# A change to a kernel

A Trainium2 kernel in raw Bass. Each change is traced through the code before it is run; then its result is given, and at the end why.

## The kernel

This version passes the check below. Parts that the changes do not touch are left out, as marked.

~~~python
from contextlib import ExitStack
import numpy as np
import concourse.bass as bass
from concourse import mybir
from concourse.alu_op_type import AluOpType as ALU
FP32 = mybir.dt.float32
BF16 = mybir.dt.bfloat16
I32 = mybir.dt.int32
ACT = mybir.ActivationFunctionType
AX = mybir.AxisListType
EPS_MSG = 1e-07
LN_EPS = 1e-05
# ... lines 13 to 18 left out
class Shapes:
    def __init__(self, nodes, edges, layers):
        self.N, self.E, self.L = nodes, edges, layers
# ... lines 22 to 33 left out
        self.ND = -(-nodes // 128)
        self.NN = 128 * self.ND
        assert self.ND == len(OVER) == len(EDGES) == 2 * self.pairs - 1
        singles = 25
        self.groups = [(b, 1) for b in range(singles)]
        self.groups += [(b, 2) for b in range(singles, self.ND, 2)]
        self.singles = singles
        self.G = len(self.groups)
        assert sum(n for _, n in self.groups) == self.ND
        self.V = OVER
        self.K = EDGES
        self.S = [self.G + v for v in self.V]
        self.SP = max(self.S)
# ... lines 47 to 51 left out
        self.TC = -(-self.ET // 127)
        self.CH = 128 * self.TC
        self.NC = -(-edges // 512)
        self.SB = -(-self.ET // 16)
        self.clear = 7
        self.cleared = [min(int((128 * t + 128 + SLACK) * nodes / edges + 1), self.NN - 1)
# ... lines 58 to 67 left out
for _n, _w in (("ident", 128), ("iota", 128), ("be", 128), ("prow", 1), ("prow2", 1),
# ... lines 69 to 89 left out
def scratch(nc, S, T):
    def dram(name, shape, dt=FP32):
        T[name] = nc.dram_tensor(name, shape, dt, kind="Internal").ap()
    dram("tbl", [2 * S.RP, 64])
    dram("slotd", [128 * S.CH, 1], I32)
    dram("ovd", [128 * S.CH, 1])
# ... lines 96 to 100 left out
def build(nc, S, T):
    PE, VE, AE, GP, SP = nc.tensor, nc.vector, nc.scalar, nc.gpsimd, nc.sync
    ND, G = S.ND, S.G
    top = ExitStack()
    def sb(name, shape, dt=FP32, ctx=None):
        return (ctx or top).enter_context(nc.sbuf_tensor(name, shape, dt))
    with top:
# ... lines 108 to 110 left out
        pe_s, ve_s, ae_s = (next(names) for _ in range(3))
        ld_s = [next(names) for _ in range(8)]
        st_s = [next(names) for _ in range(8)]
        pk_s, io_s, x_s, e_s, o_s = (next(names) for _ in range(5))
        gq_s = [next(names) for _ in range(16)]
        fl_s = [next(names) for _ in range(7)]
        def fresh():
            return Count(pe_s), Count(ve_s), Count(ae_s)
        def clear_all():
            nc.all_engine_barrier()
            GP.dma_reset(range(gq_s[0].num, gq_s[-1].num + 1))
            GP.sem_clear(range(sems[0].num, sems[-1].num + 1))
            nc.all_engine_barrier()
        def vwait(value):
            VE.wait_ge(ve_s, value)
        def awaits(engine, *tokens):
            for token in tokens:
                engine.wait_ge(*token)
        bank = [top.enter_context(nc.psum_tensor(f"bank{i}", [128, 512], FP32)) for i in range(8)]
# ... lines 130 to 132 left out
        ident, iota, be, prow, prow2, base, full, iota1, we = (
            kept[n] for n in ("ident", "iota", "be", "prow", "prow2", "base", "full", "iota1", "we"))
# ... lines 135 to 138 left out
        tgi = sb("tgi", [128, S.TC, 128], I32)
        srt = sb("srt_t", [128, ND, 4])
        flag = sb("flag", [128, 1], I32)
# ... lines 142 to 148 left out
        nwi = sb("nwi", [128, 4, 2], I32)
        def rsqrt_steps(V, v, y, f, g, i, w):
            vwait(w)
            k = V(VE.tensor_scalar(i, v.bitcast(I32), 1, None, ALU.logical_shift_right))
            V(VE.tensor_scalar(f, v, -0.5, None, ALU.mult))
            yield
            vwait(k)
            k = V(VE.tensor_scalar(y.bitcast(I32), i, -1, RSQRT_SEED, ALU.mult, ALU.add))
            yield
            for _ in range(3):
                vwait(k)
                if v.shape[-1] == 2:
                    for c in (0, 1):
                        k = V(VE.scalar_tensor_tensor(g[:, c:c + 1], y[:, c:c + 1],
                                                      f[:, c:c + 1], y[:, c:c + 1],
                                                      ALU.mult, ALU.mult))
                else:
                    k = V(VE.tensor_tensor(g, y, y, ALU.mult))
                    vwait(k)
                    k = V(VE.tensor_tensor(g, g, f, ALU.mult))
                yield
                vwait(k)
                k = V(VE.scalar_tensor_tensor(y, g, 1.5, y, ALU.add, ALU.mult))
                yield
            return k
        def straight(steps):
            while True:
                try:
                    next(steps)
                except StopIteration as e:
                    return e.value
        def norm(V, src, width, out):
# ... lines 181 to 188 left out
            q = V(VE.tensor_scalar(nwf[:, 0, :], mv[:, :, 1], LN_EPS, None, ALU.add))
            yield
            q = yield from rsqrt_steps(V, nwf[:, 0, :], nwf[:, 1, :], nwf[:, 2, :],
                                       nwf[:, 3, :], nwi[:, 0, :], q)
            vwait(q)
            for s in (0, 1):
                q = V(VE.tensor_scalar(out[:, s, 0:width], src[:, s, 0:width], mv[:, s, 0:1],
                                       nwf[:, 1, s:s + 1], ALU.subtract, ALU.mult))
            yield
            return q
        def encoder(P, A, ctx, tag, span, before, may_write):
            lo, hi = span
            ea = sb("ea_" + tag, [128, 3, 1024], FP32, ctx)
            es = sb("es_" + tag, [128, 4, 16, 64], FP32, ctx)
            ea_l = [Landed(s) for s in st_s[0:3]]
            es_l = [Landed(s) for s in gq_s[0:4]]
# ... lines 205 to 212 stand in the diff
            for b in range(lo, hi):
                if b + 2 < hi:
                    load(b + 2)
                awaits(PE, ea_at[b])
                if b - lo >= 2:
                    PE.wait_ge(ae_s, k_ev[b - 2])
                else:
                    awaits(PE, *before)
                for q in range(8):
                    k = PE.matmul(
                        bank[2 * (b % 2) + q // 4][:, 128 * (q % 4):128 * (q % 4) + 128],
                        ea[:, b % 3, 128 * q:128 * q + 128], we, start=True, stop=True)
                k_enc[b] = P(k)
                AE.wait_ge(pe_s, k_enc[b])
                if b - lo >= 4:
                    awaits(AE, es_at[b - 4])
                for q in (0, 1):
                    k_ev[b] = A(AE.copy(es[:, b % 4, 8 * q:8 * q + 8, :].rearrange(
                        "p t f -> p (t f)"), bank[2 * (b % 2) + q][:, :]))
                GP.wait_ge(ae_s, k_ev[b])
                for i in range(16):
                    t = 16 * b + i
                    if t < S.ET:
                        awaits(GP, *may_write(t))
                        n = min(128, S.E - 128 * t)
                        es_at[b] = es_l[b % 4](GP.indirect_dma_start(
                            T["ecell"], bass.IndirectOffsetOnAxis(
                                ap=tgi[0:n, t % S.TC, t // S.TC:t // S.TC + 1], axis=0),
                            es[0:n, b % 4, i, :], None))
                yield
            return [es_at[b] for b in range(max(lo, hi - 4), hi)]
        def prepare():
            P, V, A = fresh()
            W = S.CH + 128
            with ExitStack() as pc:
                cst = sb("cst", [128, CONST_COLS - KEEP_COLS], FP32, pc)
                c = {n: cst[:, a - KEEP_COLS:b - KEEP_COLS] for n, (a, b) in CONST.items()
                     if a >= KEEP_COLS}
                dc = sb("dc", [128, W], I32, pc)
                sc = sb("sc", [128, W], I32, pc)
                sh = sb("sh", [128, W], I32, pc)
                cell = sb("cell", [128, W], FP32, pc)
                key = sb("key", [128, 2, W], BF16, pc)
# ... lines 256 to 262 stand in the diff
                clr = sb("clr", [128, 32 * S.SP], FP32, pc)
                tin = sb("tin", [128, S.L], FP32, pc)
# ... lines 265 to 271 stand in the diff
                n2 = 2 * S.pairs
                mu = sb("mu", [128, 4, n2], FP32, pc)
                mui = sb("mui", [128, n2], I32, pc)
                one = sb("one", [128, 128], FP32, pc)
                oneb = sb("oneb", [128, 128], BF16, pc)
                lowb = sb("lowb", [128, 128], BF16, pc)
                nb = sb("nb", [128, 128], FP32, pc)
                zrow = sb("zrow", [1, 160], FP32, pc)
                nod = sb("nod", [128, 8, ND + 1], FP32, pc)
                ni = sb("ni", [128, 3, ND], I32, pc)
                node4 = sb("node4", [128, ND, 4], FP32, pc)
                bad = sb("bad", [128, 8], FP32, pc)
                tot = sb("tot", [128, 2], FP32, pc)
                tmp = sb("tmp", [128, ND], FP32, pc)
                ext = sb("ext", [128, 1], FP32, pc)
# ... lines 287 to 289 left out
                z_l, w_l = Landed(st_s[5]), Landed(st_s[6])
                fl_l = [Landed(s) for s in fl_s]
                dl = T["dl2"].tensor
                got_d = d_l(SP.dma_start(dc[:, :], bass.AP(dl, 0, [[S.CH, 128], [1, W]])))
                got_m = m_l(SP.dma_start(smp[:, :], bass.AP(T["smp"].tensor, 0,
                                                            [[0, 128], [1, S.NC]])))
                got_s = s_l(SP.dma_start(sc[:, :], bass.AP(T["sl2"].tensor, 0,
                                                           [[S.CH, 128], [1, W]])))
                c_l(AE.dma_start(keep[:, :], T["cst"][:, 0:KEEP_COLS]))
                got_c = c_l(AE.dma_start(cst[:, :], T["cst"][:, KEEP_COLS:CONST_COLS]))
                got_x = x_l(AE.dma_start(xt[:, :], T["xt2"]))
# ... lines 301 to 311 stand in the diff
                V(VE.memset(zrow[:, :], 0.0))
                PE.wait_ge(ve_s, k_one)
                for _ in range(24):
# ... lines 315 to 337 stand in the diff
                    if i >= 2:
                        PE.wait_ge(ae_s, k_q[i - 2])
                    k = P(PE.matmul(bank[i % 2][:, 0:w], c["cen"], xt[:, c0:c0 + w],
# ... lines 341 to 355 stand in the diff
                awaits(VE, got_m, got_c)
                k_junk = {}
                for d in range(ND):
                    if d >= 3:
                        vwait(k_junk[d - 3])
                    k = k_junk[d] = V(VE.tensor_scalar(junk[:, d % 3, 0:S.NC], smp[:, :], nodes[:, d:d + 1], -1.0,
                                           ALU.is_lt, ALU.add, accum_out=cf[:, d:d + 1]))
# ... lines 363 to 366 left out
                GP.wait_ge(ve_s, k)
                row_at, k_row = {}, {}
                def fetch_rows(d):
                    if d >= 4:
                        GP.wait_ge(ve_s, k_row[d - 4])
                    row_at[d] = rw_l[d % 4](GP.indirect_dma_start(
                        rw[:, d % 4, :], None, T["dch"],
                        bass.IndirectOffsetOnAxis(ap=ni[:, 0, d:d + 1], axis=0)))
                def count_rows(d):
                    awaits(VE, row_at[d])
                    if d >= 3:
                        vwait(k_row[d - 3])
                    k_row[d] = V(VE.tensor_scalar(junk[:, d % 3, :], rw[:, d % 4, :], nodes[:, d:d + 1],
                                                  0.0, ALU.is_lt, ALU.add,
                                                  accum_out=rl[:, d:d + 1]))
                    if d + 4 < ND:
# ... lines 383 to 406 stand in the diff
                k_zo = V(VE.tensor_tensor(zo[:, :, :], zs[:, :, :], nb[:, None, :].broadcast_to(
                    [128, S.pairs, 128]), ALU.add))
                k_zz = V(VE.tensor_tensor(zs[:, :, :], zs[:, :, :], c["bn"][:, None, :]
                                          .broadcast_to([128, S.pairs, 128]), ALU.add))
                SP.wait_ge(ve_s, k_zz)
                for j0, s in ((0, 0), (1, 1)):
                    lo, hi = (0, S.NP) if s == 0 else (S.NP, S.NN)
# ... lines 414 to 420 left out
                for j0, s in ((0, 0), (1, 1)):
                    n, at = S.pairs - j0, S.pairs * s
                    left = zo[:, j0:S.pairs, 64 * s:64 * s + 64]
                    for part in range(3):
                        to = zp[:, at:at + n, 64 * part:64 * part + 64]
                        k = V(VE.tensor_copy(to, left))
                        vwait(k)
                        if part < 2:
                            k = V(VE.tensor_tensor(rest[:, 0:n, :], left, to, ALU.subtract))
                            left = rest[:, 0:n, :]
                            vwait(k)
                SP.wait_ge(ve_s, k)
# ... lines 433 to 542 stand in the diff
                flat = key[:, :, :].rearrange("p a b -> p (a b)")[:, 0:NB]
                ohr = flat.rearrange("p (b d) -> p b d", b=64)
                zero = eq[:, :, :].rearrange("p a b -> p (a b)")[:, 0:NB]
                before = xt[:, 0:NB]
                total, scan = (t[:, :, :].rearrange("p j c -> p (j c)")[:, 0:NB] for t in (zo, zs))
                k_zero = V(VE.memset(zero, 0.0))
                for e in (VE, AE):
                    awaits(e, z_at)
                vwait(k_zero)
                k = V(VE.tensor_scalar(tmp[:, :], deg, 0.0, None, ALU.is_gt))
                awaits(VE, ov_at)
                vwait(k)
                k = V(VE.tensor_tensor(ov, ov, tmp[:, :], ALU.mult))
# ... lines 556 to 562 stand in the diff
                    if i >= 2:
                        PE.wait_ge(ae_s, k_b[i - 2])
                        PE.wait_ge(ve_s, k_t[i - 2])
                    PE.matmul(bank[4 + i % 2][:, 0:w], lowb[:, :], flat[:, a:a + w],
                              start=True, stop=True)
                    k = P(PE.matmul(bank[6 + i % 2][:, 0:w], oneb[:, :], flat[:, a:a + w],
                                    start=True, stop=True))
                    AE.wait_ge(pe_s, k)
                    k_b[i] = A(AE.copy(before[:, a:a + w], bank[4 + i % 2][:, 0:w]))
                    VE.wait_ge(pe_s, k)
                    k_t[i] = V(VE.tensor_copy(total[:, a:a + w], bank[6 + i % 2][:, 0:w]))
# ... lines 574 to 577 left out
                k = V(VE.tensor_tensor(scan, scan, total, ALU.subtract))
                vwait(k)
                VE.wait_ge(ae_s, k_b[len(k_b) - 1])
                k = V(VE.tensor_tensor(scan, scan, before, ALU.add))
                vwait(k)
                k = V(VE.tensor_tensor(scan, scan, flat, ALU.mult))
                vwait(k)
                k = V(VE.tensor_reduce(rank, scan.rearrange("p (b d) -> p d b", b=64),
                                       AX.X, ALU.add))
                vwait(k)
# ... lines 588 to 600 stand in the diff
                awaits(VE, got_r, got_t)
                k = None
                for i, (a, b, op) in enumerate(((srt[:, :, 3], c["most_v"], ALU.is_gt),
                                                (srt[:, :, 1], c["most_k"], ALU.is_gt),
                                                (srt[:, :, 1], c["real"], ALU.is_lt),
                                                (rp, c["least"], ALU.is_lt))):
# ... lines 607 to 610 left out
                    k = V(VE.tensor_reduce(bad[:, 1 + i:2 + i], tmp[:, :], AX.X, ALU.max))
# ... lines 612 to 614 left out
                k = V(VE.tensor_reduce(bad[:, 5:6], tmp[:, 0:S.L], AX.X, ALU.max))
                PE.wait_ge(ve_s, k)
                k = P(PE.matmul(bank[4][:, 0:6], one[:, :], bad[:, 0:6], start=True, stop=True))
                VE.wait_ge(pe_s, k)
                k = V(VE.tensor_reduce(tot[:, 0:1], bank[4][:, 0:6], AX.X, ALU.add))
                vwait(k)
                k = V(VE.tensor_scalar(tot[:, 1:2], tot[:, 0:1], 0.0, None, ALU.is_equal))
                vwait(k)
                k_fast = V(VE.tensor_copy(flag[:, :], tot[:, 1:2]))
                awaits(SP, z_at, *straight(encoding))
                awaits(SP, *fl_at.values())
                for e in (PE, VE, AE, GP, SP):
                    e.wait_ge(ve_s, k_fast)
        def sorted_path():
            with ExitStack() as fc:
# ... lines 630 to 632 left out
                wri = sb("wri", [128, ND], I32, fc)
                dci = sb("dci", [128, ND], I32, fc)
                outi = sb("outi", [128, ND], I32, fc)
                ovi = sb("ovi", [128, S.voff[-1]], I32, fc)
# ... lines 637 to 652 left out
        def lay(z, h, npd, wri, dci, outi, ovi, yc):
            P, V, A = fresh()
            K, SM = max(S.K), S.SP
            rpi = sb("rpi", [128, ND], I32, yc)
            cmb = sb("cmb", [128, 2, 64], I32, yc)
            sl = sb("sl", [128, 2, 64], I32, yc)
# ... lines 659 to 664 left out
            lct = sb("lct", [128, G], BF16, yc)
# ... lines 666 to 674 left out
            V(VE.tensor_tensor(npd[:, :], full, srt[:, :, 1], ALU.subtract))
            V(VE.tensor_scalar(wri[:, :], srt[:, :, 2], float(S.RT + 1), None, ALU.add))
            V(VE.tensor_scalar(outi[:, :], srt[:, :, 2], float(S.front), None, ALU.add))
            V(VE.tensor_copy(i1b[:, :], iota1))
            k_idb = V(VE.tensor_copy(idb[:, :], ident))
            k_z = V(VE.memset(z[:, 0, 64:128], 0.0))
            V(VE.memset(h[:, :, :], 0.0))
            encoding = encoder(P, A, yc, "b", (S.SB // 4, S.SB), [], lambda t: [])
            cm_at, oh_at, k_code, k_bc, k_cast, k_eq, k_oh = {}, {}, {}, {}, {}, {}, {}
            zg_at = [None]
            n_four = [0]
            fours = [list(range(a, min(a + 4, S.singles))) for a in range(0, S.singles, 4)]
            fours += [list(range(a, min(a + 4, G))) for a in range(S.singles, G, 4)]
            def fetch(d):
                if d >= 2:
                    GP.wait_ge(ve_s, k_code[d - 2])
                cm_at[d] = cm_l[d % 2](GP.indirect_dma_start(
                    cmb[:, d % 2, :], None, T["slotd"],
                    bass.IndirectOffsetOnAxis(ap=rpi[:, d:d + 1], axis=0)))
                u, i = S.where[d]
                zg_at[0] = zg_l(GP.indirect_dma_start(
                    z[:, u, 64 * i:64 * i + 64], None, T["zraw"],
                    bass.IndirectOffsetOnAxis(ap=dci[:, d:d + 1], axis=0)))
            def block(d):
                n, kk = S.S[d], S.K[d]
                k = V(VE.tensor_scalar(valid[:, 0:kk], iota[:, 0:kk], srt[:, d, 1:2], None,
                                       ALU.is_lt))
                awaits(VE, cm_at[d])
                V(VE.tensor_scalar(sl[:, 0, 0:kk], cmb[:, d % 2, 0:kk], 127, None,
                                   ALU.bitwise_and))
                k_code[d] = k = V(VE.tensor_scalar(sl[:, 1, 0:kk], cmb[:, d % 2, 0:kk], 7, None,
                                                   ALU.logical_shift_right))
                vwait(k)
                k = V(VE.scalar_tensor_tensor(slk[:, 0:kk], sl[:, 0, 0:kk], 1.0, valid[:, 0:kk],
                                              ALU.add, ALU.mult))
# ... lines 710 to 713 left out
                k = V(VE.tensor_tensor(now, i1b[:, 0:n][:, :, None].broadcast_to([128, n, kk]),
                                       slk[:, 0:kk][:, None, :].broadcast_to([128, n, kk]),
                                       ALU.is_equal))
                yield
                vwait(max(k, k_sr))
                k = V(VE.tensor_tensor(num, now, srk[:, 0:kk][:, None, :].broadcast_to(
                    [128, n, kk]), ALU.mult))
                yield
                vwait(k)
                k = V(VE.tensor_reduce(code[:, 0:n], num, AX.X, ALU.add))
                yield
                vwait(k)
                if d:
                    VE.wait_ge(pe_s, k_bc[n_four[0] - 1])
                k_lc = V(VE.tensor_tensor(lct[:, :], code[:, 0:G], base, ALU.subtract))
                V(VE.tensor_copy(ovi[:, S.voff[d]:S.voff[d + 1]], code[:, G:n]))
                yield
                for four in fours:
# ... lines 732 to 734 left out
                    if m >= 4:
                        PE.wait_ge(ae_s, k_cast[m - 4])
                    for j, s in enumerate(four):
                        q = PE.matmul(bank[4 + m % 4][:, 128 * j:128 * j + 128],
                                      lct[:, s:s + 1].broadcast_to([128, 128]), idb[:, :],
                                      start=True, stop=True)
                    k_bc[m] = P(q)
                    AE.wait_ge(pe_s, k_bc[m])
                    if m >= 4:
                        AE.wait_ge(ve_s, k_eq[m - 4])
                    w = 128 * len(four)
                    k_cast[m] = A(AE.copy(cb[:, m % 4, 0:w], bank[4 + m % 4][:, 0:w]))
                    VE.wait_ge(ae_s, k_cast[m])
                    if four[0] == 0 and d >= 2:
                        awaits(VE, oh_at[d - 2])
                    b0, wide = S.groups[four[0]]
                    to = oh[:, d % 2, 128 * b0:128 * b0 + wide * w]
                    if wide == 1:
                        q = V(VE.tensor_scalar(to, cb[:, m % 4, 0:w], prow, None, ALU.is_equal))
                    else:
                        to = to.rearrange("p (a t i) -> p a t i", t=2, i=128)
                        now = cb[:, m % 4, 0:w].rearrange("p (a i) -> p a i", i=128)
                        for t in (0, 1):
                            q = V(VE.tensor_scalar(to[:, :, t, :], now, (prow, prow2)[t], None,
                                                   ALU.is_equal))
                    k_eq[m] = q
# ... lines 761 to 768 left out
            GP.wait_ge(ve_s, k_z)
# ... lines 770 to 779 left out
            awaits(SP, *done, *oh_at.values(), zg_at[0])
            vwait(V.n)
            clear_all()
        def layer(number, tag, args):
            (z, h, npd, wri, dci, outi, ovi, xb, gb, mx, top_x, cm, ds, nt, zb, zr) = args
            final = tag == "last"
            P, V, A = fresh()
            lc = ExitStack()
            with lc:
# ... lines 789 to 817 left out
                def load_x(d):
                    if d >= 2:
                        GP.wait_ge(ve_s, k["mul"][d - 2])
# ... lines 821 to 824 left out
                def load_oh(d):
                    if d >= 2:
                        SP.wait_ge(pe_s, k["pass"][d - 2])
                    at["oh"][d] = ohl_l[d % 2](SP.dma_start(oh[:, d % 2, :], T["ohd"][d]))
                def gathers(d):
                    if d >= 2:
                        GP.wait_ge(ve_s, k["over"][d - 2])
# ... lines 832 to 836 left out
                def passes(d, j):
                    if j == 0:
                        awaits(PE, at["oh"][d])
# ... lines 840 to 854 left out
                def add(d, j):
                    if j == 0:
                        awaits(VE, at["x"][d])
                    VE.wait_ge(pe_s, k["pass"][d, j])
                    lo, hi = 8 * j, min(G, 8 * j + 8)
                    x = x_of(d, lo, hi)
                    k["add"][d] = V(VE.tensor_tensor(x, gps[j % n_gp][:, 0:64 * (hi - lo)], x,
                                                     ALU.add))
# ... lines 863 to 865 left out
                def over(d):
                    awaits(VE, at["g"][d], at["x"][d])
                    x = x_of(d, G, S.S[d])
                    k["over"][d] = V(VE.tensor_tensor(x, gb[d % 2][:, 0:64 * S.V[d]], x, ALU.add))
                def most(d):
                    n, src = S.S[d], xb[d % 2]
                    q = max(k["over"][d], k["add"][d])
                    if d >= 2:
                        VE.wait_ge(ae_s, k["cm"][d - 2])
# ... lines 875 to 890 left out
                def sub(d, i):
# ... lines 892 to 894 left out
                    if n >= n_ep:
                        VE.wait_ge(pe_s, k["sums"][ring_user[n - n_ep]])
# ... lines 897 to 906 left out
                def mul(d, i):
                    a, b = slices(d)[i]
                    r = ring(d, i)
                    VE.wait_ge(ae_s, k["exp"][d, i])
# ... lines 911 to 924 left out
                def fold(d):
                    u, i = S.where[d]
                    VE.wait_ge(pe_s, k["sums"][d, len(slices(d)) - 1])
# ... lines 928 to 932 left out
                    if i == len(S.units[u]) - 1:
                        waiting.append(u)
# ... lines 935 to 937 left out
                def node_unit(u):
# ... lines 939 to 944 left out
                    for i, d in enumerate(blocks):
                        VE.wait_ge(ae_s, k["cm"][d])
# ... lines 947 to 972 left out
                    AE.wait_ge(pe_s, q)
                    q = A(AE.copy(ot[:, :], NB[:, 0:128]))
                    yield
                    PE.wait_ge(ae_s, q)
                    q = P(PE.matmul(NA[:, 0:256], ot[:, :], w1, start=True, stop=True))
                    yield
                    VE.wait_ge(pe_s, q)
# ... lines 980 to 987 left out
                    AE.wait_ge(pe_s, q)
# ... lines 989 to 991 left out
                    PE.wait_ge(ae_s, q)
# ... lines 993 to 996 left out
                    VE.wait_ge(pe_s, q)
# ... lines 998 to 1011 left out
                    if u >= 2:
                        awaits(VE, zs_at[u - 2])
                    vwait(q)
                    to = zb[:, r, :, 0:64]
                    y = na[:, 0, :, :]
                    if final:
                        awaits(VE, at["xg"][blocks[-1]])
# ... lines 1019 to 1021 left out
                        GP.wait_ge(ve_s, q)
# ... lines 1023 to 1034 left out
                    for part in range(3):
                        to = parts[:, :, 64 * part:64 * part + 64]
# ... lines 1037 to 1044 left out
                    GP.wait_ge(ve_s, q)
# ... lines 1046 to 1049 left out
                def between(n=1):
                    for _ in range(n):
                        if not running and waiting:
                            running.append(node_unit(waiting.pop(0)))
# ... lines 1054 to 1060 left out
                awaits(VE, got_p)
                k_nt = V(VE.tensor_scalar(nt[:, :], tcol, -1.0, None, ALU.mult))
                AE.wait_ge(ve_s, k_nt)
                awaits(AE, got_p)
                awaits(PE, got_p)
                def fetch_out(u):
                    if u >= 2:
                        GP.wait_ge(ve_s, k["node", "out"][u - 2])
# ... lines 1069 to 1078 left out
                if final:
                    k_xg = V(VE.memset(xg[:, :, 1, :], 0.0))
                    GP.wait_ge(ve_s, k_xg)
                load_x(0)
                gathers(0)
                awaits(PE, got_z)
# ... lines 1085 to 1113 left out
                while waiting or running:
                    between()
                for e in (GP, VE):
                    awaits(e, zs_at[len(S.units) - 2], zs_at[len(S.units) - 1])
# ... lines 1118 to 1124 left out
        def general_layers(gs):
            NP, NT = S.NP, S.NT
# ... lines 1127 to 1145 left out
            n2 = 2 * S.pairs
            lo_b = S.N - NP + S.front
            P, V, A = fresh()
            with ExitStack() as pc:
# ... lines 1150 to 1154 left out
                mu = sb("gmu", [128, 4, 8], FP32, pc)
                mui = sb("gmui", [128, 8], I32, pc)
                zo = sb("gzo", [128, 4, 128], FP32, pc)
                xt = h[:, :, :].rearrange("p j c -> p (j c)")
# ... lines 1159 to 1161 left out
                SP.dma_start(xt[64:128, :], T["xt"][:, lo_b:lo_b + NP]).then_inc(x_s, 16)
# ... lines 1163 to 1177 left out
                SP.dma_start(xt[0:64, :], T["xt"][:, bass.ds(first_row, NP)]).then_inc(x_s, 16)
# ... lines 1179 to 1194 left out
                for g in range(0, S.pairs, 4):
# ... lines 1196 to 1200 left out
                    AE.wait_ge(pe_s, k)
                    A(AE.activation(sq[:, 0:w], X[0][:, 0:w], ACT.Square))
                    k = A(AE.activation(xr[:, 0:w], X[0][:, 0:w], ACT.Relu))
                    PE.wait_ge(ae_s, k)
# ... lines 1205 to 1209 left out
                    VE.wait_ge(pe_s, k)
# ... lines 1211 to 1240 left out
            def node_pair(j, cnt, row0, n_io):
                P, V, A = cnt
# ... lines 1243 to 1247 left out
                AE.wait_ge(pe_s, k_t)
# ... lines 1249 to 1251 left out
                VE.wait_ge(ae_s, k_ds)
# ... lines 1253 to 1270 left out
                AE.wait_ge(pe_s, q)
                k_ot = A(AE.copy(ot[:, :], NB[:, 0:128]))
                yield
                PE.wait_ge(ae_s, k_ot)
                k_w1 = P(PE.matmul(NA[:, 0:256], ot[:, :], w1, start=True, stop=True))
                yield
                VE.wait_ge(pe_s, k_w1)
# ... lines 1278 to 1285 left out
                AE.wait_ge(pe_s, q)
# ... lines 1287 to 1289 left out
                PE.wait_ge(ae_s, k_yt)
# ... lines 1291 to 1294 left out
                VE.wait_ge(pe_s, k_w2)
# ... lines 1296 to 1321 left out
            def general():
                with ExitStack() as gc:
# ... lines 1324 to 1335 left out
                    def per_edge(body, chained):
                        with VE.Fori(0, 128) as e:
                            d = VE.value_load(dn[0:1, bass.ds(e, 1)], min_val=0, max_val=2 * NP)
                            body(d, e).then_inc(e_s, 1)
                            if chained:
                                VE.wait_ge(e_s, 1)
                                VE.sem_clear(e_s)
                    def one_tile(sweep, s, t):
                        P, V, A = fresh()
# ... lines 1345 to 1350 left out
                        GP.wait_ge(ve_s, k)
# ... lines 1352 to 1371 left out
                        AE.wait_ge(pe_s, k)
                        for a in (0, 1):
                            k = A(AE.activation(r2[:, a, :], X[0][:, 0:64], ACT.Relu))
                        PE.wait_ge(ae_s, k)
                        k = P(PE.matmul(MT[:, 0:128], r2f, ti[:, :], start=True, stop=True))
                        VE.wait_ge(pe_s, k)
# ... lines 1378 to 1386 left out
                        VE.wait_ge(pe_s, k)
                        V(VE.tensor_copy(rr[:, :], NA[:, 0:128]))
                        per_edge(lambda d, e: VE.tensor_copy(col(rm, e), col(top_m, d)), False)
                        VE.wait_ge(e_s, 128)
# ... lines 1391 to 1393 left out
                        VE.wait_ge(ae_s, k)
                        VE.sem_clear(e_s)
# ... lines 1396 to 1408 left out
            def put_out(V, parts):
                vwait(V.n)
                for a, b in parts:
                    VE.tensor_tensor(h[:, a:b, :], xs[:, a:b, :, :].rearrange(
                        "p j s f -> p j (s f)"), z[:, a:b, :], ALU.add).then_inc(e_s, 1)
                    SP.wait_ge(e_s, 1 + out_parts.index((a, b)))
# ... lines 1415 to 1424 left out
            with nc.Fori(0, S.L) as number:
# ... lines 1426 to 1429 left out
                P, V, A = fresh()
# ... lines 1431 to 1451 left out
def lay_out(S, a):
    N, E, NP, NT = S.N, S.E, S.NP, S.NT
# ... lines 1454 to 1463 left out
    def tiles(v):
        two = np.stack([v[:128 * NT].reshape(NT, 128),
# ... lines 1466 to 1487 left out
    def diagonal(w):
        n = w.shape[1]
        two = np.zeros((128, 2 * n), f32)
# ... lines 1491 to 1526 left out
def kernel(**inputs):
# ... lines 1528 to 1530 left out
    S = Shapes(a["x"].shape[0], a["src"].shape[0], a["L0_gnn_t"].shape[0])
    laid = lay_out(S, a)
    nc = bacc.Bacc("TRN2", target_bir_lowering=False, num_devices=1)
    T = {k: nc.dram_tensor("in_" + k, list(v.shape), mybir.dt.from_np(v.dtype),
                           kind="ExternalInput").ap() for k, v in laid.items()}
    T["out"] = nc.dram_tensor("out_0", [S.front + S.NN, 64], FP32, kind="ExternalOutput").ap()
# ... lines 1537 to 1540 left out
~~~

## The check

Each version is built for the chip and then run in the instruction-level simulator with its race detector on. The run must end, and the outputs must be finite and agree with the reference within bounds. A version can fail by a data race, a semaphore race, a deadlock, NaN or inf, wrong values, a read of memory that it has not written, or a refusal by the build. The simulator fills memory that was never written with NaN and refuses most reads of bytes that still belong to an earlier tile. The race detector takes semaphore waits and drains, with what follows from them, as order. Queue order serves between TensorE's matmuls and transposes, except in the row-tile case below; on another engine it does not order a compute instruction's write after an earlier compute instruction's read, whatever the distance. It also counts as data races, when nothing orders them, two engines on one PSUM bank and 32-partition quadrant, reads included; two matmuls from different row tiles of one tiling mode into one bank and quadrant; and two Pool instructions in which different Q7 cores both read or both write the same 16 partitions, the cores being counted from each operand's start partition. A wait on an engine's compute instruction covers its earlier compute instructions. Most reads of SBUF or PSUM bytes last written under another tensor's name are refused, padding included.

## Change 1, to the kernel above

~~~diff
--- before.py
+++ after.py
@@ -205,8 +205,8 @@
             k_enc, k_ev, ea_at, es_at = {}, {}, {}, {}
             def load(b):
                 if b - lo >= 3:
-                    SP.wait_ge(pe_s, k_enc[b - 3])
-                ea_at[b] = ea_l[b % 3](SP.dma_start(
+                    AE.wait_ge(pe_s, k_enc[b - 3])
+                ea_at[b] = ea_l[b % 3](AE.dma_start(
                     ea[:, b % 3, :], T["ea2"][:, 1024 * b:1024 * b + 1024]))
             load(lo)
             load(lo + 1)
@@ -256,7 +256,7 @@
                 eq = sb("eq", [128, 2, S.CH + 64], BF16, pc)
                 dup = sb("dup", [128, S.CH + 64], BF16, pc)
                 same = sb("same", [128, S.CH + 64], FP32, pc)
-                run = sb("run", [128, S.CH + 64], FP32, pc)
+                run = sb("run", [128, W], FP32, pc)
                 smp = sb("smp", [128, S.NC], I32, pc)
                 rw = sb("rw", [128, 4, 576], I32, pc)
                 junk = sb("junk", [128, 3, 576], BF16, pc)
@@ -265,7 +265,7 @@
                 xt = sb("xt", [128, S.NP], FP32, pc)
                 zs = sb("zs", [128, S.pairs, 128], FP32, pc)
                 zo = sb("zo", [128, S.pairs, 128], FP32, pc)
-                sh2 = xt[:, 0:W].bitcast(I32)
+                sh2 = run[:, :].bitcast(I32)
                 xr = zo[:, :, :].rearrange("p j c -> p (j c)")
                 rest = sb("rest", [128, S.pairs, 64], FP32, pc)
                 sq = sb("sq", [128, 2, 512], FP32, pc)
@@ -301,11 +301,11 @@
                 got_t = t_l(AE.dma_start(tin[:, :], bass.AP(T["t"].tensor, 0,
                                                             [[0, 128], [1, S.L]])))
                 GP.memset(clr[:, :], 0.0).then_inc(e_s, 1)
-                AE.wait_ge(e_s, 1)
+                SP.wait_ge(e_s, 1)
                 fl_at = {}
                 for i in range(2 * ND):
                     g = i // 2 // S.clear
-                    fl_at[g] = fl_l[g](AE.dma_start(
+                    fl_at[g] = fl_l[g](SP.dma_start(
                         bass.AP(T["ecell"].tensor, 4096 * S.SP * i,
                                 [[32 * S.SP, 128], [1, 32 * S.SP]]), clr[:, :]))
                 k_one = V(VE.memset(one[:, :], 1.0))
@@ -315,23 +315,22 @@
                     PE.matmul(bank[7][:, 0:128], one[:, :], one[:, :], start=True, stop=True)
                 awaits(PE, got_c, got_x)
                 groups = [(g, min(4, S.pairs - g)) for g in range(0, S.pairs, 4)]
-                half = (len(groups) + 1) // 2 - 1 or 1
                 k_q, k_v, k_p, k_m = {}, {}, {}, {}
                 def variances(i):
                     g, n = groups[i]
                     PE.wait_ge(ae_s, k_q[i])
                     for q in range(n):
                         j = g + q
-                        k_v[i] = P(PE.matmul(bank[2 if i < half else 3][:, 2 * j:2 * j + 2],
+                        k_v[i] = P(PE.matmul(bank[7][:, 2 * j:2 * j + 2],
                                              sq[:, i % 2, 128 * q:128 * q + 128], c["ms"],
                                              start=True, stop=True))
                 def encode(i):
                     g, n = groups[i]
-                    if i >= 4:
-                        PE.wait_ge(ve_s, k_m[i - 4])
+                    if i >= 2:
+                        PE.wait_ge(ve_s, k_m[i - 2])
                     for j in range(g, g + n):
                         k_p[i] = P(PE.matmul(
-                            bank[4 + i % 4][:, 128 * (j - g):128 * (j - g) + 128],
+                            bank[5 + i % 2][:, 128 * (j - g):128 * (j - g) + 128],
                             xr[:, 128 * j:128 * j + 128], c["wn"], start=True, stop=True))
                 for i, (g, n) in enumerate(groups):
                     c0, w = 128 * g, 128 * n
@@ -341,15 +340,98 @@
                                     start=True, stop=True))
                     if i:
                         variances(i - 1)
-                    if 3 <= i < 7:
-                        encode(i - 3)
                     AE.wait_ge(pe_s, k)
                     if i >= 2:
                         AE.wait_ge(pe_s, k_v[i - 2])
                     A(AE.activation(sq[:, i % 2, 0:w], bank[i % 2][:, 0:w], ACT.Square))
                     k_q[i] = A(AE.activation(xr[:, c0:c0 + w], bank[i % 2][:, 0:w], ACT.Relu))
                 variances(len(groups) - 1)
-                first_left = len(k_p)
+                awaits(VE, got_s, got_d)
+                k = V(VE.tensor_scalar(sh[:, :], sc[:, :], 7, None, ALU.logical_shift_right))
+                vwait(k)
+                k = V(VE.tensor_scalar(sh2, sh[:, :], float(S.singles), None, ALU.add))
+                vwait(k)
+                k = V(VE.tensor_scalar(sh2, sh2, 1, None, ALU.logical_shift_right))
+                vwait(k)
+                k = V(VE.tensor_tensor(cell[:, :], sh[:, :], sh2, ALU.min))
+                vwait(k)
+                k = V(VE.tensor_scalar(sh[:, :], dc[:, :], 3, 6, ALU.bitwise_and,
+                                       ALU.logical_shift_left))
+                vwait(k)
+                V(VE.tensor_tensor(key[:, 0, :], sh[:, :], cell[:, :], ALU.add))
+                k = V(VE.tensor_tensor(key[:, 1, 0:W - 1], sh[:, 1:W], cell[:, 1:W], ALU.add))
+                N = S.CH + 64
+                def as_far_back(r, to):
+                    a = 64 - r if r % 2 == 0 else 63 - r
+                    return V(VE.tensor_tensor(to, key[:, 0, 64:64 + N],
+                                              key[:, r % 2, a:a + N], ALU.is_equal))
+                vwait(k)
+                k_or = {}
+                k = as_far_back(1, dup[:, :])
+                for r in range(2, 63, 2):
+                    two = []
+                    for q in (r, r + 1):
+                        if q < 63:
+                            if q in k_or:
+                                vwait(k_or[q])
+                            two.append((q, as_far_back(q, eq[:, q % 2, :])))
+                    for q, k_eq in two:
+                        vwait(max(k, k_eq))
+                        k = k_or[q + 2] = V(VE.tensor_tensor(dup[:, :], dup[:, :],
+                                                             eq[:, q % 2, :], ALU.max))
+                V(VE.tensor_tensor(same[:, :], dc[:, 64:W], dc[:, 63:W - 1], ALU.subtract))
+                k_same = V.n
+                vwait(k_same)
+                k = V(VE.tensor_reduce(ext[:, :], same[:, :], AX.X, ALU.min))
+                vwait(k)
+                V(VE.tensor_scalar(bad[:, 0:1], ext[:, :], 0.0, None, ALU.is_lt))
+                k = V(VE.tensor_scalar(same[:, :], same[:, :], 0.0, None, ALU.is_equal))
+                vwait(k)
+                k = V(VE.tensor_tensor_scan(run[:, 0:N], same[:, :], dup[:, :], 0.0,
+                                            ALU.mult, ALU.add))
+                vwait(k)
+                SP.wait_ge(ve_s, k)
+                w_l(SP.dma_start(T["ovd"].rearrange("(p c) o -> p (c o)", p=128), run[:, 64:N]))
+                k = V(VE.scalar_tensor_tensor(same[:, :], run[:, 0:N], float(G - 1), cell[:, 64:W],
+                                              ALU.add, ALU.subtract))
+                vwait(k)
+                k = V(VE.tensor_tensor(same[:, :], same[:, :], dup[:, :], ALU.mult))
+                vwait(k)
+                k = V(VE.tensor_tensor(same[:, :], same[:, :], cell[:, 64:W], ALU.add))
+                vwait(k)
+                k = V(VE.tensor_scalar(same[:, :], same[:, :], float(S.SP - 1), None, ALU.min))
+                vwait(k)
+                k_tg = V(VE.scalar_tensor_tensor(cell[:, 0:S.CH], dc[:, 128:W], float(S.SP),
+                                                 same[:, 64:N], ALU.mult, ALU.add))
+                k = V(VE.scalar_tensor_tensor(sh[:, 0:S.CH], sc[:, 128:W], 128.0,
+                                              same[:, 64:N], ALU.mult, ALU.add))
+                SP.wait_ge(ve_s, k)
+                w_at = w_l(SP.dma_start(T["slotd"].rearrange("(p c) o -> p (c o)", p=128),
+                                        sh[:, 0:S.CH]))
+                PE.wait_ge(ve_s, k_tg)
+                k_tgi = {}
+                for j in range(S.TC):
+                    n = j // 4
+                    if j % 4 == 0 and n >= 2:
+                        PE.wait_ge(ve_s, k_tgi[n - 2])
+                    k = P(PE.transpose(bank[4 + n % 2][:, 128 * (j % 4):128 * (j % 4) + 128],
+                                       cell[:, 128 * j:128 * j + 128], ident))
+                    if j % 4 == 3 or j == S.TC - 1:
+                        VE.wait_ge(pe_s, k)
+                        a = j - j % 4
+                        k_tgi[n] = V(VE.tensor_copy(
+                            tgi[:, a:j + 1, :].rearrange("p j c -> p (j c)"),
+                            bank[4 + n % 2][:, 0:128 * (j + 1 - a)]))
+                k_tgi = V.n
+                GP.wait_ge(ve_s, k_tgi)
+                PE.wait_ge(ve_s, k_tgi)
+                encoding = encoder(P, A, pc, "a", (0, S.SB // 4),
+                                   [(ae_s, k_q[len(groups) - 1])],
+                                   lambda t: [fl_at[S.cleared[t]]])
+                def background(n=1):
+                    for _ in range(n):
+                        next(encoding, None)
+                background(2)
                 nodes = c["node"]
                 cf, rl, rp, rend, deg, ov, rank = (nod[:, i, 0:ND] for i in range(7))
                 V(VE.memset(nod[:, 2, ND:ND + 1], float(S.E)))
@@ -383,24 +465,19 @@
                         fetch_rows(d + 4)
                 for d in range(4):
                     fetch_rows(d)
+                background()
                 V(VE.tensor_tensor(nb[:, :], c["bn"], be, ALU.add))
+                VE.wait_ge(pe_s, k_v[len(groups) - 1])
+                k = V(VE.tensor_scalar(mu[:, 0, :], bank[7][:, 0:n2], LN_EPS, None, ALU.add))
+                k = straight(rsqrt_steps(V, mu[:, 0, :], mu[:, 1, :], mu[:, 2, :], mu[:, 3, :],
+                                         mui[:, :], k))
+                vwait(k)
                 for i, (g, n) in enumerate(groups):
-                    if i in (0, half):
-                        end = half if i == 0 else len(groups)
-                        a, b = 2 * g, min(n2, 8 * end)
-                        VE.wait_ge(pe_s, k_v[end - 1])
-                        k = V(VE.tensor_scalar(mu[:, 0, a:b], bank[3 if i else 2][:, a:b], LN_EPS,
-                                               None, ALU.add))
-                        k_var = k
-                        k = straight(rsqrt_steps(V, mu[:, 0, a:b], mu[:, 1, a:b], mu[:, 2, a:b],
-                                                 mu[:, 3, a:b], mui[:, a:b], k))
-                        vwait(k)
-                    if i >= first_left:
-                        encode(i)
+                    encode(i)
                     VE.wait_ge(pe_s, k_p[i])
                     k_m[i] = V(VE.tensor_tensor(
                         zs[:, g:g + n, :].rearrange("p j (s f) -> p (j s) f", s=2),
-                        bank[4 + i % 4][:, 0:128 * n].rearrange("p (a f) -> p a f", f=64),
+                        bank[5 + i % 2][:, 0:128 * n].rearrange("p (a f) -> p a f", f=64),
                         mu[:, 1, 2 * g:2 * g + 2 * n][:, :, None].broadcast_to([128, 2 * n, 64]),
                         ALU.mult))
                 vwait(k_m[len(groups) - 1])
@@ -433,110 +510,31 @@
                 for lo in (1, S.RT + 1):
                     z_at = z_l(SP.dma_start(T["ztab"][lo:lo + S.NN, 64:160].rearrange(
                         "(b p) c -> p b c", p=128), zpw[:, :, :]))
-                awaits(VE, got_s, got_d)
-                k = V(VE.tensor_scalar(sh[:, :], sc[:, :], 7, None, ALU.logical_shift_right))
-                vwait(k)
-                k = V(VE.tensor_scalar(sh2, sh[:, :], float(S.singles), None, ALU.add))
-                vwait(k)
-                k = V(VE.tensor_scalar(sh2, sh2, 1, None, ALU.logical_shift_right))
-                vwait(k)
-                k = V(VE.tensor_tensor(cell[:, :], sh[:, :], sh2, ALU.min))
-                vwait(k)
-                k = V(VE.tensor_scalar(sh[:, :], dc[:, :], 3, 6, ALU.bitwise_and,
-                                       ALU.logical_shift_left))
-                vwait(k)
-                V(VE.tensor_tensor(key[:, 0, :], sh[:, :], cell[:, :], ALU.add))
-                k = V(VE.tensor_tensor(key[:, 1, 0:W - 1], sh[:, 1:W], cell[:, 1:W], ALU.add))
-                N = S.CH + 64
-                counted = 0
-                def as_far_back(r, to):
-                    a = 64 - r if r % 2 == 0 else 63 - r
-                    return V(VE.tensor_tensor(to, key[:, 0, 64:64 + N],
-                                              key[:, r % 2, a:a + N], ALU.is_equal))
-                vwait(k)
-                k_or = {}
-                k = as_far_back(1, dup[:, :])
-                for r in range(2, 63, 2):
-                    two = []
-                    for q in (r, r + 1):
-                        if q < 63:
-                            if q in k_or:
-                                vwait(k_or[q])
-                            two.append((q, as_far_back(q, eq[:, q % 2, :])))
-                    for q, k_eq in two:
-                        vwait(max(k, k_eq))
-                        k = k_or[q + 2] = V(VE.tensor_tensor(dup[:, :], dup[:, :],
-                                                             eq[:, q % 2, :], ALU.max))
-                    for _ in range(2):
-                        if counted < ND:
-                            count_rows(counted)
-                            counted += 1
-                while counted < ND:
-                    count_rows(counted)
-                    counted += 1
-                V(VE.tensor_tensor(same[:, :], dc[:, 64:W], dc[:, 63:W - 1], ALU.subtract))
-                k_same = V.n
-                vwait(k_same)
-                k = V(VE.tensor_reduce(ext[:, :], same[:, :], AX.X, ALU.min))
-                vwait(k)
-                V(VE.tensor_scalar(bad[:, 0:1], ext[:, :], 0.0, None, ALU.is_lt))
-                k = V(VE.tensor_scalar(same[:, :], same[:, :], 0.0, None, ALU.is_equal))
-                vwait(k)
-                k = V(VE.tensor_tensor_scan(run[:, :], same[:, :], dup[:, :], 0.0,
-                                            ALU.mult, ALU.add))
-                vwait(k)
-                SP.wait_ge(ve_s, k)
-                w_l(SP.dma_start(T["ovd"].rearrange("(p c) o -> p (c o)", p=128), run[:, 64:N]))
+                for d in range(ND):
+                    count_rows(d)
+                    if d % 4 == 3:
+                        background()
+                vwait(k_row[ND - 1])
                 k_rp = V(VE.scalar_tensor_tensor(rp, cf, 512.0, rl, ALU.mult, ALU.add))
-                k = V(VE.scalar_tensor_tensor(same[:, :], run[:, :], float(G - 1), cell[:, 64:W],
-                                              ALU.add, ALU.subtract))
                 PE.wait_ge(ve_s, k_rp)
                 PE.matmul(bank[4][:, 0:ND], c["shift"], nod[:, 2, 0:ND], start=True, stop=False)
                 k_sh = P(PE.matmul(bank[4][:, 0:ND], c["wrap"], nod[:, 2, 1:ND + 1],
                                    start=False, stop=True))
-                vwait(k)
-                k = V(VE.tensor_tensor(same[:, :], same[:, :], dup[:, :], ALU.mult))
                 VE.wait_ge(pe_s, k_sh)
-                V(VE.tensor_copy(rend, bank[4][:, 0:ND]))
+                k_re = V(VE.tensor_copy(rend, bank[4][:, 0:ND]))
                 k_e = V(VE.tensor_scalar(tmp[:, :], bank[4][:, 0:ND], -1.0, 0.0, ALU.add, ALU.max))
                 vwait(k_e)
                 k_oi = V(VE.tensor_copy(ni[:, 1, :], tmp[:, :]))
-                V(VE.tensor_tensor(deg, rend, rp, ALU.subtract))
-                k = V(VE.tensor_tensor(same[:, :], same[:, :], cell[:, 64:W], ALU.add))
-                vwait(k)
-                k = V(VE.tensor_scalar(same[:, :], same[:, :], float(S.SP - 1), None, ALU.min))
-                vwait(k)
-                k_tg = V(VE.scalar_tensor_tensor(cell[:, 0:S.CH], dc[:, 128:W], float(S.SP),
-                                                 same[:, 64:N], ALU.mult, ALU.add))
-                k = V(VE.scalar_tensor_tensor(sh[:, 0:S.CH], sc[:, 128:W], 128.0,
-                                              same[:, 64:N], ALU.mult, ALU.add))
-                SP.wait_ge(ve_s, k)
-                w_at = w_l(SP.dma_start(T["slotd"].rearrange("(p c) o -> p (c o)", p=128),
-                                        sh[:, 0:S.CH]))
-                PE.wait_ge(ve_s, k_tg)
-                for j in range(S.TC):
-                    k = P(PE.transpose(bank[4 + j // 4][:, 128 * (j % 4):128 * (j % 4) + 128],
-                                       cell[:, 128 * j:128 * j + 128], ident))
-                    if j % 4 == 3 or j == S.TC - 1:
-                        VE.wait_ge(pe_s, k)
-                        a = j - j % 4
-                        k_tgi = V(VE.tensor_copy(
-                            tgi[:, a:j + 1, :].rearrange("p j c -> p (j c)"),
-                            bank[4 + j // 4][:, 0:128 * (j + 1 - a)]))
+                vwait(k_oi)
+                k_deg = V(VE.tensor_tensor(deg, rend, rp, ALU.subtract))
                 GP.wait_ge(ve_s, k_oi)
                 awaits(GP, w_at)
                 for d in range(ND):
                     ov_at = ov_l(GP.indirect_dma_start(
                         ov[:, d:d + 1], None, T["ovd"],
                         bass.IndirectOffsetOnAxis(ap=ni[:, 1, d:d + 1], axis=0)))
-                GP.wait_ge(ve_s, k_tgi)
-                encoding = encoder(P, A, pc, "a", (0, S.SB // 4),
-                                   [(ae_s, k_q[len(groups) - 1]), (ve_s, k_var)],
-                                   lambda t: [fl_at[S.cleared[t]]])
-                def background(n=1):
-                    for _ in range(n):
-                        next(encoding, None)
-                background(4)
+                background(2)
+                vwait(k_deg)
                 V(VE.tensor_copy(oneb[:, :], one[:, :]))
                 V(VE.tensor_copy(lowb[:, :], c["lower"]))
                 NB = 64 * ND
@@ -556,7 +554,7 @@
                 vwait(k)
                 k = V(VE.tensor_tensor(ohr, c["bins"][:, :, None].broadcast_to(
                     [128, 64, ND]), ov[:, None, :].broadcast_to([128, 64, ND]), ALU.is_equal))
-                PE.wait_ge(ve_s, max(k, k_tgi))
+                PE.wait_ge(ve_s, k)
                 k_b, k_t = {}, {}
                 for i, a in enumerate(range(0, NB, 512)):
                     w = min(512, NB - a)
@@ -588,13 +586,13 @@
                 V(VE.tensor_copy(ni[:, 2, :], rank))
                 for i, v in enumerate((rp, deg, nodes, ov)):
                     k = V(VE.tensor_copy(node4[:, :, i], v))
-                background(5)
+                background(4)
                 GP.wait_ge(ve_s, k)
                 for d in range(ND):
                     srt_at = srt_l(GP.indirect_dma_start(
                         T["srt"], bass.IndirectOffsetOnAxis(ap=ni[:, 2, d:d + 1], axis=0),
                         node4[:, d, :], None))
-                background(4)
+                background(3)
                 awaits(SP, srt_at)
                 got_r = r_l(SP.dma_start(srt[:, :, :], T["srt"].rearrange("(d p) c -> p d c",
                                                                           p=128)))
~~~

### Trace

**Step 1. Inventory.**
- H1: encoder `load` moves from SP to AE. It touches `ea`, `ea_l` on `st_s[0:3]` and `pe_s`, for spans "a" and "b".
- H2/H3: `run` widens from CH+64 to W=CH+128, and `sh2` becomes a view of `run`, not of `xt`.
- H4: the `ecell` clears move from AE to SP, with the wait on `e_s`.
- H5: variances go to bank 7 and `encode` to banks 5 and 6. `half` goes.
- H6: in the group loop the early `encode` goes. The duplicate/slot/transposes block moves up here, transposes use banks 4 and 5, and the encoder starts here.
- H7: one `mu` computation over `0:n2`, and `encode(i)` for all groups.
- H8: the old block goes. `count_rows` runs in its own loop with `background()`. `rp`, `rend` and `deg` are reordered.
- H9: `PE.wait_ge(ve_s, k)` replaces the max with `k_tgi`.
- H10: background counts become 4 and 3.

**Step 2. H1: can AE block itself?** `load(b+2)` makes AE wait for `k_enc[b-1]`. Trip b=0: loads 0 and 1, then load 2, no wait. Trip b=1: load 3 waits for `k_enc[0]`. PE's batch 0 needs `ea_at[0]`, issued on AE earlier, and `before`. Trip b=5: load 7 waits for `k_enc[4]`, whose PE batch waits for `k_ev[2]`, already on AE's queue. Every token waited on belongs to an instruction emitted earlier, so no cycle forms. Slot reuse: load 3 overwrites slot 0 after PE finished batch 0, and PE had awaited `ea_at[0]`, so the slot's semaphore has one DMA in flight. The same holds in `lay`, where all `ea` loads have been awaited by PE before `clear_all`.

**Step 3. H2/H3: `sh2` in `run`.** `sh2` is written first from `sh`, shifted in place after `vwait(k)`, and read by the `min` into `cell`. The scan writes `run[:, 0:N]` many waits later. Reads of `run` are `64:N` and `0:N` with N=CH+64, both scan-written under the name `run`. Does the ovd DMA meet a later write of `run`? None is printed. Growth is 256 bytes per partition; the total cannot be formed from the printed lines.
`xt` keeps its PE reads. The later AE copy into `before` follows AE's wait on those matmuls.

**Step 4. H4.** GP's memset increments `e_s`, and SP waits for 1 before the 2·ND DMAs. Each encoder scatter in `prepare` awaits `fl_at[S.cleared[t]]` on GP. The memset is earlier on GP's queue and SP's DMAs are earlier than SP's wait for VE, so nothing holds them. At the end `awaits(SP, *fl_at.values())` covers the reads of `clr`.

**Step 5. H5: bank 7.** The 24 warm-up matmuls and the variance matmuls are both PE, full-array, in queue order. Each variance has `start=True` on its own two columns, and the Trainium skill's PSUM page says this clears bits and not data, so earlier columns keep their values. VE reads `bank[7][:, 0:n2]` after `k_v[last]`. Columns run from 2·0 to 2(pairs−1)+1, exactly n2. The next PE write of bank 7 is `bank[6 + i % 2]` at i=1, behind `PE.wait_ge(ve_s, k)`, which is later than the `mu` read.
`sq` reuse: AE waits `k_v[i-2]` as before.

**Step 6. H6: moved arithmetic.** `awaits(VE, got_s, got_d)` moved along, and no constant `c[...]` is read by VE there. PE had awaited `got_c`, so `ident` is present. In the duplicate loop, `eq` slot q%2 at q=4 waits for `k_or[4]`, set when q=2 was folded. The last trip r=62 has only q=62. `same` is overwritten after the reduce that reads it is waited on. `cell[:, 0:CH]` is rewritten only after the add reading `cell[64:W]` was waited on. `w_l` carries two DMAs, but only the final token `w_at` is waited for.

**Step 7. H6: transposes.** j=0..3 fill bank 4, n=0; j=4..7 fill bank 5. At j=8, n=2, PE waits for `k_tgi[0]` before rewriting bank 4, while VE may still read bank 5. Then `k_tgi = V.n` and both GP and PE wait for it. `encode(0)` on bank 5 thus follows VE's read.

**Step 8. H6: encoder banks.** Batches use banks 0 to 3. AE's reads of banks 0 and 1 are covered by `(ae_s, k_q[last])`. Does the dropped `(ve_s, k_var)` matter? VE no longer reads banks 2 or 3, since the variances left them.

**Step 9. H7.** `encode(2)` waits `k_m[0]`, bank 5. It reads `xr`, written by AE, and PE waited on all `k_q` in `variances`. `k_zo` overwrites `zo` after VE waited the last `k_p`. The width n2 is not 2, so `rsqrt_steps` takes its general arm, with a wait between dependent steps.

**Step 10. H8.** `count_rows(0)` writes `junk` slot 0 after waits later than the coarse counts. `fetch_rows(4)` waits `k_row[0]`, just emitted. `vwait(k_row[ND-1])` precedes `rp`. Bank 4 is written after PE waits `k_rp`, beyond VE's `tgi` copies. `vwait(k_e)` covers `rend`, and `deg` is read after `vwait(k_deg)`. `tmp` is rewritten after `k_oi` was waited on.
H9: `k` is later than the `tgi` copies, so the max is not missed.

**Step 11. Can `background` exhaust the generator?** `straight(encoding)` must still obtain the returned list; an exhausted generator would give None and `*None` would stop the build. Printed calls are 2+1+ND//4+2+4+3 = 12+ND//4. Yields are SB//4. `flat`, `zero` and the seven `fl_s` bound the sizes: if seven clear groups are all used, ND is 43 to 49. `eq` must hold 64·ND elements, so 2(CH+64) ≥ 64·ND. ND=47 gives CH ≥ 1440, TC ≥ 12, ET ≥ 1398, SB ≥ 88, SB//4 ≥ 22, against 23 calls. With about 32 edges per node, 6000 nodes would give ET=1500, SB=94 and 23 yields: exactly enough, since call 23 stops at the last yield. The real sizes are left out, so this stays open and close.

**Step 12. Weighing.** Bank, buffer and semaphore orders all close on printed waits, and no cycle appears. The riskiest new access is `encode` on bank 5 after VE's transposes copies, closed by `PE.wait_ge(ve_s, k_tgi)`. The remaining risk is the generator count of step 11, a build stop if it overshoots, with the small space growth behind it. The forecast is a pass.

Verdict before the run: it passes the check (chance of passing: 80 in 100).

### Result

The version passed the check.

## Why change 1 passed

A near version failed with a data race:

~~~text
RaceCondition: Single-core race (core 0)
READ(nod) without proper synchronization with prior op WRITE(nod) which is DVE instruction #279, but this READ is only synchronized with DVE instructions through #278.
Prior Instruction I-2232 : DVE TensorScalarPtr wait:S[m1]>=276 out=[dt.bfloat16@junk_set+576:[[1728, 128], [1, 576]], dt.float32@nod_set+96:[[400, 128], [1, 1]]] in=[dt.int32@rw_set+1152:[[2304, 128], [1, 576]], dt.float32@cst_set+816:[[1079, 128], [1, 1]], 0] op0=AluOpType.is_lt reverse0=False op1=AluOpType.add reverse1=False apply_transpose=False is_tensor_scalar_addr=False is_scalar_tensor_tensor=False is_tensor_tensor_scan=False negate_second_output=False  update:S[m1]++1
[cut]
~~~

From that version to this one:

~~~diff
--- before.py
+++ after.py
@@ -515,4 +515,5 @@
                     if d % 4 == 3:
                         background()
+                vwait(k_row[ND - 1])
                 k_rp = V(VE.scalar_tensor_tensor(rp, cf, 512.0, rl, ALU.mult, ALU.add))
                 PE.wait_ge(ve_s, k_rp)
~~~

The easiest place to break is the row count's hand-over to `k_rp`. In the passing kernel, `count_rows` ran inside the duplicate loop, and `k_same = V.n` with `vwait(k_same)` came before `k_rp`, so every count was covered. The change moves that block above the counts, and its waits go with it.

Inside `count_rows`, `vwait(k_row[d - 3])` looks three back, so the last call covers only ND-4.

The near version's message shows this. The `nod` row is 400 elements, which is 8·(ND+1), so ND is 49. Write #279 goes to `nod_set+96`, which is 50+46, so column 46 of `rl`. It carries `wait:S[m1]>=276`, which is row 43. Row 48 waits for row 45, #278, hence "only synchronized with DVE instructions through #278". Rows 46, 47 and 48 stay uncovered. The message cuts off the reader, which is likely `k_rp`, since it reads `rl` next.

The one differing line, `vwait(k_row[ND - 1])`, waits for row 48 and so for all earlier ones.

The deciding rule comes from the message: queue order on DVE does not order this read after the write. The Trainium skill's "VectorE: DVE Perf Modes" page agrees for back-to-back instructions: its DRAIN does not make a same-engine read-after-write safe.

On a chip. No chip run of this version is shown, and a pass in the simulator leaves that open.

The trace in hindsight. The forecast was right. Step 10 decided it: "`vwait(k_row[ND-1])` precedes `rp`". It named the line, but not the three-back wait that makes it necessary, and step 12 ranked `encode` on bank 5 as riskier.



Step 11 rested on guessed sizes. The near message gives ND=49, so the calls are 12+12=24. The pass therefore settles that SB//4 is at least 24 and that the `background` calls do not exhaust the generator. It also settles the space doubt of step 3, since the build accepted 256 more bytes per partition.

To carry over. When a block is moved away from between a VectorE loop and the reader of its accumulator outputs, check which wait inside the block covered the loop's last trips. A wait that looks three trips back leaves the last three uncovered.
